# A change to a kernel

A Trainium2 kernel in raw Bass. Each change is traced through the code before it is run; then its result is given, and at the end why.

## The inputs

From the reference program:

~~~python
kernel_name = 'mk_hybrid_d1_jaxref_r8_02cb15'
~~~

The reference program's inputs, by name, type and shape:

~~~text
L0_attn_a_x: float32 [2, 1024, 256]
L0_attn_a_w_qkv: float32 [256, 288]
L0_attn_a_b_qkv: float32 [288]
L0_attn_a_w_fc: float32 [256, 256]
L0_attn_a_b_fc: float32 [256]
L0_attn_b_Wq: float32 [256, 256]
L0_attn_b_Wk: float32 [256, 256]
L0_attn_b_Wv: float32 [256, 256]
L0_attn_b_Wo: float32 [256, 256]
L0_ffn_w12: float32 [8, 256, 256]
L0_ffn_w3: float32 [8, 256, 128]
L0_ffn_router_w: float32 [8, 256]
L0_ffn_expert_bias: float32 [8]
L0_ffn_sw1: float32 [1024, 256]
L0_ffn_sw2: float32 [1024, 256]
L0_ffn_sw3: float32 [256, 1024]
~~~

## The kernel

This version passes the check below. Parts that the changes do not touch are left out, as marked.

~~~python
from contextlib import ExitStack
import numpy as np
import concourse.bass as bass
from concourse import mybir
F32 = mybir.dt.float32
F32R = mybir.dt.float32r
BF16 = mybir.dt.bfloat16
U16 = mybir.dt.uint16
U32 = mybir.dt.uint32
ACT = mybir.ActivationFunctionType
ALU = mybir.AluOpType
AX = mybir.AxisListType
NB, N, E = 2, 1024, 256
H, D = 16, 16
P = 128
T = NB * N
TT = T // P
CH = 512
NCH = T // CH
TC = CH // P
KE = E // P
G = H // 4
STEPS = NB * G
QT = N // P
HALF = QT // 2
NEXP = 8
SHARED = 8
UNITS = SHARED + NEXP
FS = SHARED * NCH
RING = 4
SPAIRS = (2 * T // P + NEXP) // 2
SLOTS = 2 * SPAIRS * P
GBUFS = 8
PLACE = (3, 0, 1, 2)
RPAIRS = 4
POOL_EXPERTS = 6
LATE = 2 * SHARED - RING
ITEMS = [(u, 0) for u in range(3)] + [(u, 1) for u in range(3)] + [(u, c) for u in range(3, SHARED) for c in (0, 1)] + \
        [(u, c) for u in range(SHARED) for c in (2, 3)]
OPENING = 3
RANK_AT, FIND_AT = 6, 13
ROUTE_BEHIND = {3: (0,), 4: (1,), 5: (2,), 6: (4, 5), 7: (6,), 13: (7,), 14: (8,), 15: (9,)}
FIND_BEHIND = {8: (0, 1, 2), 9: (3,), 10: (4,), 11: (5,), 12: (6,), 13: (7,)}
FIND = 10
UNIT_IN_ROUTED = 4
EXPERT_BEHIND = {12: 6, 14: 7}
COMBINE_BEHIND = [{18: 3, 19: 3, 20: 3, 21: 1, 22: 3, 23: 3, 24: 1, 25: 1, 26: 1, 27: 3, 28: 3, 29: 3, 30: 3, 31: 1},
                  {**{e: 3 for e in range(18, 28)}, 28: 2}]
STATS_BEHIND = {21: 0, 24: 1}
NORMAL_BEHIND = {25: 0, 26: 1}
TURNED = {27: 0, 28: 1}
ROOTS_BEHIND = 18
WIDTH = 3 * E
ROUTE = 2 * TT + 32
EPS = 1e-5
NEG = -1e30
ROWS = 96
ALIBI = 6
GATES = 16
FAR = -32768.0
# ... lines 61 to 68 stand in the diff
        if qt >= HALF:
            units += [(qt, 0, j, 1, CH, False) for j in range(4)]
        width = P * (qt % HALF + 1)
        share = min(4, CH // width)
        units += [(qt, qt // HALF, j, share, width, True) for j in range(0, 4, share)]
    return units
SU = score_units()
NSU = len(SU) + 1
FIRST_HALF = sum(qt < HALF for qt, *_ in SU)
BY_KEYS = [(kt, part) for kt in range(QT) for part in range(kt // HALF, 2)]
BY_HALVES = sorted(BY_KEYS, key=lambda quad: (quad[1], quad[0]))
NQ = len(BY_KEYS)
PIECES = 4 * NQ
HALF_PIECES = 4 * HALF
def quads(s):
    return BY_HALVES if s == 0 else BY_KEYS
def last_of(s, part):
    return max(n for n, (_, a) in enumerate(quads(s)) if a == part)
def queries(s, q):
    kt, part = quads(s)[q]
    return max(CH * part, P * kt), CH * (part + 1)
def quarter(s, q):
    kt, part = quads(s)[q]
    if s == 0 and part:
        return kt % 2, 1 - kt // 2 % 2
    return kt % 2, part
def last_quad(S, q):
    own, former = ([n for n in range(NQ) if quarter(t % STEPS, n) == quarter(S % STEPS, q)] for t in (S, S - 1))
    at = own.index(q)
    if at:
        return NQ * S + own[at - 1]
    return NQ * (S - 1) + former[-1] if S else None
def unit_base(S):
    return NSU * S - len(range(0, S, STEPS))
def units_behind_pieces(l, lead):
    work = np.array([[queries(s, n // 4)[1] - queries(s, n // 4)[0] + P for n in range(PIECES)] for s in range(STEPS)], float)
    at = (np.arange(STEPS)[:, None] + np.cumsum(work, 1) / work.sum(1)[:, None]).flatten()
    cost = np.array([share * width + P for _, _, _, share, width, _ in SU] + [4 * CH], float)
    through = np.cumsum(cost) / cost.sum()
    behind = [[] for _ in at]
    left = range(BEFORE_PIECES[l], len(SU))
    for i, u in enumerate(left):
        behind[(SECOND_AT[l] - 1) * i // len(left)].append((0, u))
    behind[SECOND_AT[l]] += [(1, 0), (0, NSU - 1)]
    for i in range(AHEAD[l]):
        behind[SECOND_AT[l] + (HALF_PIECES - SECOND_AT[l]) * i // AHEAD[l]].append((1, 1 + i))
    n = HALF_PIECES
    for u in range(1 + AHEAD[l], NSU):
        t = at[SECOND_AT[l]] + (SECOND_BY - at[SECOND_AT[l]]) * (u - AHEAD[l]) / (NSU - 1 - AHEAD[l])
        while at[n] < t - 1e-9:
            n += 1
        behind[n].append((1, u))
    for s in range(2, STEPS):
        for u, t in enumerate(s - 1 - lead + through):
            while at[n] < t - 1e-9 or u > 1 and n < PIECES - 1:
                n += 1
            behind[n].append((s, u))
    return behind
BEFORE_PIECES = (20, 31)
SECOND_AT = (HALF_PIECES - 1, 9)
SECOND_BY = 0.98
AHEAD = (8, 8)
UNITS_BEHIND = [units_behind_pieces(l, 0.2) for l in range(2)]
FC_BEHIND = {10 + 3 * t: t for t in range(QT)}
PV_LAG = 2
PV_BEHIND = 1
INVERT_AT, DIVIDE_BEHIND = (6, 27), (2, 4)
QKV = [[("kv", 0), ("q", 0), ("q", 1)],
       [("q", 0), ("q", 1), ("k", 0), ("k", 1), ("v", 0), ("v", 1)]]
SPLIT = [3, 4]
PBUFS = 6
QKV_ORDER = [[(c, m) for c in range(NCH) for m in range(3)],
             [(c, m) for c in range(NCH) for m in range(6)]]
TURN_BEHIND = {(1, 3): 2, (1, 5): 3}
UNITS_BEHIND_GROUP = {(2, 0): (0, 2), (2, 1): (2, 4), (2, 2): (4, 6), (2, 3): (6, 9), (2, 4): (9, 11), (2, 5): (11, 13),
                      (3, 0): (13, 16), (3, 1): (16, 19), (3, 2): (19, 22), (3, 3): (22, 25), (3, 4): (25, 28), (3, 5): (28, 31)}
FIRST_BEHIND = (2, 5)
def qkv_index(l, c, m):
    return (l and NCH * len(QKV[0])) + QKV_ORDER[l].index((c, m))
PART_KINDS = [QKV[l][m][0] for l in range(2) for _ in range(NCH) for m in range(SPLIT[l])]
# ... lines 149 to 152 left out
def split_index(l, c, m):
    return (l and NCH * SPLIT[0]) + SPLIT[l] * c + m
# ... lines 155 to 171 left out
def program(nc, x, w_a, b_a, fc_a, b_fc, w_b, fc_b, w_units, router, ebias, iota, consts, slopes, krows, out):
# ... lines 173 to 184 left out
    with ExitStack() as ctx:
# ... lines 186 to 279 left out
        bank = [st_ps[0][:, 0:CH], st_ps[0][:, CH:N], st_ps[1][:, 0:CH], st_ps[1][:, CH:N],
                o_ps[:, 0:CH], o_ps[:, CH:N], su_ps[0][:, :], su_ps[1][:, :]]
# ... lines 282 to 300 left out
        high_done, rest_done, mid_done, parts_done = (sem(n) for n in ("high_done", "rest_done", "mid_done", "parts_done"))
# ... lines 302 to 304 left out
        keys_in = [sem("keys_in0"), sem("keys_in1")]
# ... lines 306 to 369 left out
        def batch_parts_out(l, b, n):
            return 16 * len(range(n, split_index(l, NCH // NB * (b + 1), 0), PBUFS))
        block = ctx.enter_context(nc.Block())
        @block.sync
        def _(sp):
# ... lines 375 to 388 left out
            def send_parts(l, c):
                for m in range(SPLIT[l]):
                    kind, mt = QKV[l][m]
                    n = split_index(l, c, m)
# ... lines 393 to 423 left out
            def load_half(l, half):
                for m in range(SPLIT[l]):
                    n = split_index(l, half, m)
# ... lines 427 to 557 left out
        def _(pool):
# ... lines 559 to 678 left out
            last_parts(0, split_index(1, 0, 0))
# ... lines 680 to 687 left out
            y = split_index(1, 0, 0)
# ... lines 689 to 692 left out
            last_parts(y + 4, split_index(1, NCH, 0))
# ... lines 694 to 697 left out
        def _(pe):
# ... lines 699 to 701 left out
                    pe.wait_ge(h_done, FS - 5 + c)
                if p % 2 and c == 3:
                    pe.wait_ge(h_done, FS * (p // 2) + 2)
                for k in range(KE):
                    out_b, before = tr_bank(p, c, k)
                    if before is not None:
                        pe.wait_ge(xtl_done, KE * NCH * p + before + 1)
                    for t in range(TC):
                        last = pe.transpose(out_b[:, P * t:P * t + P], normal_rows(p, c)[:, t, P * k:P * k + P], ident)
                    last.then_inc(tr_done, 1)
            def qkv_group(l, c, m):
                kind, mt = QKV[l][m]
                tok = slice(CH * c, CH * c + CH)
                n = qkv_index(l, c, m)
                out_b = qkv_bank(n)
                if l and n >= qkv_index(1, 0, 3):
                    taken_c, taken_m = QKV_ORDER[1][n - qkv_index(1, 0, 0) - 3]
                    if taken_m < SPLIT[1]:
                        pe.wait_ge(rest_done, split_index(1, taken_c, taken_m) + 1)
                    else:
                        pe.wait_ge(values_taken, value_index(taken_c, taken_m) + 1)
                if l == 0:
                    wait(pe, rest_done, n - 3)
                    if n >= 4 and (n - 4) % 3 == 0:
                        pe.wait_ge(vc_done, (n - 4) // 3 + 1)
                if kind == "v":
                    for t in range(2):
                        tt = TC * c + 2 * mt + t
                        ts = slice(P * tt, P * tt + P)
                        last = split_product(pe, out_b[:, E * t:E * t + E], [
                            (xt_h[:, k, ts], xt_l[:, k, ts], wp_h[:, k, 2 * E:], wp_l[:, k, 2 * E:]) for k in range(KE)])
                else:
                    col = P * (m if l == 0 else {"q": 0, "k": 2}[kind] + mt)
                    last = split_product(pe, out_b, [
                        (wp_h[:, k, col:col + P], wp_l[:, k, col:col + P], xt_h[:, k, tok], xt_l[:, k, tok])
                        for k in range(KE)])
                last.then_inc(qkv_done, 1)
            def qkv_a():
                transpose_chunk(0, 0)
                for c in range(NCH):
                    if c == 0:
                        pe.wait_ge(w_split, 2)
                    pe.wait_ge(xtl_done, KE * (c + 1))
                    qkv_group(0, c, 0)
                    if c + 1 < NCH:
                        transpose_chunk(0, c + 1)
                    qkv_group(0, c, 1)
                    qkv_group(0, c, 2)
                    n = qkv_index(0, c, 0)
                    pe.wait_ge(kv_copied, c + 1)
                    pe.wait_ge(rest_done, split_index(0, c, 0) + 1)
                    for t in range(TC):
                        last = pe.transpose(bank[4 + n % 4][:, 32 * t:32 * t + 32],
                                            yb[0:32, c % 2, P * t:P * t + P], ident[0:32, 0:32])
                    last.then_inc(vt_done, 1)
            def qkv_b():
                pe.wait_ge(w_split, 6)
                pe.wait_ge(h_done, FS)
                for c, m in QKV_ORDER[1]:
                    if c >= 2 and m == 0:
                        pe.wait_ge(xtl_done, KE * (2 * NCH + c + 1))
                    qkv_group(1, c, m)
                    if (c, m) in TURN_BEHIND:
                        transpose_chunk(2, TURN_BEHIND[c, m])
                    for u in range(*UNITS_BEHIND_GROUP.get((c, m), (0, 0))):
                        query_major(1, 0, u)
                    if (c, m) == FIRST_BEHIND:
                        transpose_half(1, 0)
            def key_stack(l, s):
                return (lambda j: ks[:, s // G, 0, :]) if l == 0 else (lambda j: ks[:, s % SBANKS, j, :])
            def query_major(l, s, u):
                qt, half, j0, share, width, diagonal = SU[u]
                n = unit_base(step_no(l, s)) + u
                if s and u == 0:
                    pe.wait_ge(stk_in[s % SBANKS], stk_count(l, s))
                    if l == 0 and s == G:
                        pe.wait_ge(keys_in[1], 16 * (len(GROUPS) + 1))
                if s == 0 and u in (0, FIRST_HALF):
                    pe.wait_ge(half_in[u // FIRST_HALF], 16 * (2 * len(GROUPS) * (l + 1) + l))
                if s == 0 and u == 0:
                    pe.wait_ge(keys_in[0], 16 * (l + 1))
                    if l:
                        pe.wait_ge(xtl_done, KE * (2 * NCH + NCH))
                if l == 0 and s == 0 and u in (1, 2):
                    pe.wait_ge(rest_done, split_index(0, NCH - 1, u) + 1)
                out_b = bank[SU_BANKS[n % len(SU_BANKS)]]
                wait(pe, su_used, n - len(SU_BANKS) + 1)
                rows = ROWS + l * ALIBI
                for a in range(share):
                    c0 = a * width
                    last = pe.matmul(out_b[:, c0:c0 + width], query_columns(s, slice(0, rows), j0 + a, P * qt, P * qt + P),
                                     key_stack(l, s)(j0 + a)[0:rows, CH * half:CH * half + width],
                                     start=True, stop=not diagonal)
                    if diagonal:
                        last = pe.matmul(out_b[:, c0 + width - P:c0 + width], identb, mask_q, start=False, stop=True)
                last.then_inc(su_ready, 1)
            def transpose_half(l, half):
                S = step_no(l, 0)
                if half:
                    pe.wait_ge(mc_done, S + 1)
                else:
                    pe.wait_ge(su_used, unit_base(S) + FIRST_HALF)
                if l == 0 and half == 0:
                    pe.wait_ge(vc_done, NCH)
                if l and half == 0:
                    pe.wait_ge(xtl_done, KE * (2 * NCH + NCH))
                pe.transpose(bank[4 + half][0:16, 0:P], mab[:, 1, half, :, :].rearrange("p j t -> p (j t)"), ident).then_inc(turned_half, 1)
            def transpose_maxima(l, s):
                S = step_no(l, s)
                n = unit_base(S) + NSU - 1
                pe.wait_ge(mc_done, S + 1)
                pe.wait_ge(su_used, n - len(SU_BANKS) + 1)
                pe.transpose(bank[SU_BANKS[n % len(SU_BANKS)]][0:32, 0:P], mc[:, S % 2, :, :].rearrange("p j t -> p (j t)"), ident).then_inc(su_ready, 1)
            def key_major(l, s, q, j):
                n = PIECES * step_no(l, s) + 4 * q + j
                if s == 0 and q == 0 and j == 0:
                    pe.wait_ge(first_in, 16 * 3 * (l + 1))
                if j == 0 and q == 0 and gated_step(l, s):
                    pe.wait_ge(gates_in, 32)
                if j == 0 and q == (0 if s else HALF):
                    pe.wait_ge(max_in[s % SBANKS], max_count(l, s))
                wait(pe, p_ready, n - len(KM_BANKS) + 1)
                rows = ROWS + l * ALIBI + 3 + gated_step(l, s) * GATES
                kt, part = quads(s)[q]
                lo, hi = queries(s, q)
                diagonal = lo == P * kt and not masks_after(l, s)
                last = pe.matmul(bank[KM_BANKS[n % len(KM_BANKS)]][:, lo - CH * part:hi - CH * part], key_stack(l, s)(j)[0:rows, P * kt:P * kt + P],
                                 query_columns(s, slice(0, rows), j, lo, hi), start=True, stop=not diagonal)
                if diagonal:
                    last = pe.matmul(bank[KM_BANKS[n % len(KM_BANKS)]][:, lo - CH * part:lo - CH * part + P], identb, mask_k, start=False, stop=True)
                last.then_inc(st_ready, 1)
            def values(l, s, q):
                S = step_no(l, s)
                b, g = divmod(s, G)
                kt, part = quads(s)[q]
                if kt == 0:
                    wait(pe, ou_done, 2 * S - 1 + part)
                lo, hi = queries(s, q)
                if lo == P * kt and masks_after(l, s):
                    pe.wait_ge(masked, QT * mask_turn(l, s) + kt + 1)
                pe.wait_ge(p_ready, PIECES * S + 4 * q + 4)
                for j in range(4):
                    last = pe.matmul(o_ps[32 * j:32 * j + 32, lo:hi], vp[:, QT * b + kt, 4 * g + j if l else 4 * (g % 2), :],
                                     exponentials(s, q, lo, hi)[:, j, :], start=kt == 0,
                                     stop=kt == (QT if part else HALF) - 1)
                last.then_inc(pv_done, 1)
            def attention(l):
                if l == 0:
                    for u in range(BEFORE_PIECES[0]):
                        query_major(0, 0, u)
                        if u == FIRST_HALF + 1:
                            transpose_half(0, 0)
                else:
                    pe.wait_ge(rest_done, split_index(1, NCH - 1, SPLIT[1]))
                    pe.wait_ge(values_taken, value_index(NCH, 4))
                for n in range(PIECES * STEPS):
                    s, piece = divmod(n, PIECES)
                    q, j = divmod(piece, 4)
                    if n in (HALF_PIECES, PIECES):
                        for early in range(n // 4 - PV_LAG, n // 4):
                            values(l, 0, early)
                    key_major(l, s, q, j)
                    if j == PV_BEHIND and n // 4 >= PV_LAG and n // 4 not in [*range(HALF, HALF + PV_LAG), *range(NQ, NQ + PV_LAG)]:
                        values(l, *divmod(n // 4 - PV_LAG, NQ))
                    for ahead, u in UNITS_BEHIND[l][n]:
                        if u < len(SU):
                            query_major(l, ahead, u)
                        elif ahead:
# ... lines 870 to 1081 left out
        def _(act):
# ... lines 1083 to 1087 left out
            def qkv(l):
# ... lines 1089 to 1091 left out
                for c, m in QKV_ORDER[l]:
# ... lines 1093 to 1106 left out
                    else:
                        y = split_index(l, c, m)
# ... lines 1109 to 1123 left out
            def middle(y):
                act.wait_ge(rest_done, y + 1)
# ... lines 1126 to 1140 left out
            def attention(l):
# ... lines 1142 to 1145 left out
                for s in range(STEPS):
                    S = step_no(l, s)
                    for n in range(PIECES):
# ... lines 1149 to 1155 left out
                        act.activation(exponentials(s, q, lo, hi)[:, j, :], bank[KM_BANKS[i % len(KM_BANKS)]][:, lo - CH * part:hi - CH * part], ACT.Exp,
# ... lines 1157 to 1270 left out
        def _(dve):
# ... lines 1272 to 1298 left out
            def split(l, c, m):
                y = split_index(l, c, m)
# ... lines 1301 to 1305 left out
                if l == 0:
                    dve.scalar_tensor_tensor(yr[:, y % 2, :], src, bias_a[:, m:m + 1], high, ALU.add, ALU.subtract).then_inc(rest_done, 1)
                else:
                    dve.tensor_tensor(yr[:, y % 2, :], src, high, ALU.subtract).then_inc(rest_done, 1)
# ... lines 1310 to 1381 left out
            def maximum(l, s, u):
# ... lines 1383 to 1392 left out
                dve.tensor_reduce(to, bank[SU_BANKS[n % len(SU_BANKS)]][:, 0:share * width].rearrange("p (j k) -> p j k", j=share),
# ... lines 1394 to 1410 left out
            def maxima_parts(l, s):
# ... lines 1412 to 1417 left out
                negative_parts(bank[SU_BANKS[n % len(SU_BANKS)]][0:32, 0:P], slice(0, 32), a, su_used, n + 1, maxima_count(l, s, 0))
# ... lines 1419 to 1791 left out
~~~

## The check

Each version is built for the chip and then run in the instruction-level simulator with its race detector on. The run must end, and the outputs must be finite and agree with the reference within bounds. A version can fail by a data race, a semaphore race, a deadlock, NaN or inf, wrong values, a read of memory that it has not written, or a refusal by the build. The simulator fills memory that was never written with NaN and refuses most reads of bytes that still belong to an earlier tile. The race detector takes semaphore waits and drains, with what follows from them, as order. Queue order serves between TensorE's matmuls and transposes, except in the row-tile case below; on another engine it does not order a compute instruction's write after an earlier compute instruction's read, whatever the distance. It also counts as data races, when nothing orders them, two engines on one PSUM bank and 32-partition quadrant, reads included; two matmuls from different row tiles of one tiling mode into one bank and quadrant; and two Pool instructions in which different Q7 cores both read or both write the same 16 partitions, the cores being counted from each operand's start partition. A wait on an engine's compute instruction covers its earlier compute instructions. Most reads of SBUF or PSUM bytes last written under another tensor's name are refused, padding included.

## Change 1, to the kernel above

~~~diff
--- before.py
+++ after.py
@@ -61,8 +61,8 @@
 GROUPS = [(0, 3), (3, 2), (5, 1)]
 LOAD_BEHIND = [1, 9, 17]
 SBANKS = 3
-KM_BANKS = (0, 1, 2)
-SU_BANKS = (3, 6, 7)
+KM_BANKS = (0, 1, 2, 3)
+SU_BANKS = (6, 7)
 def score_units():
     units = []
     for qt in range(QT):
~~~

### Trace

1. The diff has one hunk, of two constants. `KM_BANKS` goes from (0, 1, 2) to (0, 1, 2, 3), so the key-major pieces rotate over four banks and gain `st_ps[1][:, CH:N]`. `SU_BANKS` goes from (3, 6, 7) to (6, 7), so score units rotate over `su_ps[0]` and `su_ps[1]` only. The semaphores whose thresholds move are `p_ready` and `su_used`, through the two `len(...)` expressions.

2. Pieces. `wait(pe, p_ready, n - len(KM_BANKS) + 1)` becomes n - 3. Piece 4 returns to bank 0 and waits for 1, so the exponential of piece 0 is done. Piece 3 takes bank 3 with no threshold. Piece 47 takes bank 3 and waits for 44, which covers piece 43. ACT reads `bank[KM_BANKS[i % len(KM_BANKS)]]`, so writer and reader agree as long as i counts pieces. Rotation among pieces closes.

3. Who held bank 3 before piece 3 of layer 0? Score units no longer go there. The body of `tr_bank` is left out, but `qkv_a` waits `xtl_done` at `KE * (c + 1)` up to c = 3 before its last groups, which covers the chunk transposes. Later, `values` waits `PIECES * S + 4 * q + 4` of `p_ready`, so PE has seen every exponential before it leaves a layer. Whether an omitted phase uses bank 3 by number, such as the one behind `FC_BEHIND`, cannot be told.

4. Units among themselves. `wait(pe, su_used, n - len(SU_BANKS) + 1)` becomes n - 1. Unit 2 returns to bank 6 and waits for 1, that is unit 0 consumed. Unit 3 returns to bank 7 and waits for 2. `maximum` reads with the same modulus, and so do `transpose_maxima` and `maxima_parts`.

5. Could two banks deadlock? Counting `SU`: qt 0 to 3 give 1 + 2 + 4 + 4 = 11, so `FIRST_HALF` is 11; the second half gives 16 + 11 = 27; `NSU` is 39. In layer 0 PE issues unit 12 before `transpose_half(0, 0)`. Unit 12 waits `su_used` at 11, exactly the units 0 to 10 that the half transpose needs anyway. Unit 38, the first of step 1, waits for 37 and precedes the second half transpose, which needs unit 37 too. These waits ask for nothing behind the transposes. The DVE order is left out, so no cycle is shown.

6. Who held banks 6 and 7 before the first units of layer 0? `qkv_a` puts its value transposes at `bank[4 + n % 4]` with n = `qkv_index(0, c, 0)`, after `rest_done` reaches that group's count. `wait(pe, rest_done, n - 3)` is likewise the reuse rule of a four-bank rotation. With three groups per chunk, chunk 3 has groups 9, 10, 11, in banks 5, 6, 7. `SPLIT[0]` is 3, so split index equals group index: group 10 is consumed at `rest_done` 11, group 11 at 12.

7. What guards the handover? The line is `if l == 0 and s == 0 and u in (1, 2):` with `pe.wait_ge(rest_done, split_index(0, NCH - 1, u) + 1)`. Unit 1 waits for 11, unit 2 for 12. Under the old tuple units 0, 1, 2 went to banks 3, 6, 7, an exact match. Now unit 0 goes to bank 6 with no such wait, and unit 1 goes to bank 7 waiting only for 11, although bank 7 is free at 12. The wait for 12 arrives at unit 2, after both writes.

8. Does another wait close this? `su_used` thresholds for n = 0 and 1 are -1 and 0, which hold nothing back. The last `rest_done` wait in `qkv_a` is `split_index(0, 3, 0) + 1` = 10; group 11's own was 8. `kv_copied` 4 concerns the m = 0 groups. Unit 0 waits `half_in[0]` at 96 and `keys_in[0]` at 16; the printed `load_half` indexes chunk `half`, so it loads chunk 0 here, while groups 10 and 11 belong to chunk 3. The bodies of those loads are partly omitted, but no printed line ties them to group 11. For unit 1 the only added threshold, 11, stops one short.

9. The other side of the pair is DVE's `scalar_tensor_tensor(yr[:, y % 2, :], src, ...)`, which reads the group and then increments `rest_done`. For y = 11 it reads bank 7 while unit 1 may start its matmul with `start=True` there. These are different engines, and both touch all 128 partitions. The Trainium skill's PSUM page says any two engines on one bank and quadrant collide and asks for a semaphore guard by bank. PE queue order does not order DVE's read.

10. Weighing: the unguarded reuse of banks 6 and 7 at the start of layer 0 comes first and rests on missing order rather than timing. Altered Q values are a possible consequence, but the detector should report the unordered PSUM pair before any output is compared. Expected result: a data race in PSUM. The remaining doubt is whether an omitted load wait supplies the order.

Verdict before the run: it fails with a data race (chance of passing: 5 in 100).

### Result

The version failed with a data race.

~~~text
PsumBankConflict: PSUM bank conflict (core 0): PE WRITE(su_ps0) and the earlier Activation READ(su_ps0) both use PSUM bank 6, partitions 0-31, and nothing orders them: the earlier instruction is Activation instruction #36 and engine PE is only synchronized with Activation instructions through #34.
Prior Instruction I-12282 : ACT Activation wait:S[parts_out4]>=16 out=[dt.bfloat16@hml_56_set+7168:[[9216, 128], [1, 512]]] in=[dt.float32@su_ps0_set:[[512, 128], [1, 512]], dt.float32@bias_a_set+1:[[3, 128], [1, 1]], 1, 0] func=ActivationFunctionType.Identity  update:S[high_done]++1
Current Instruction I-2007 :  PE Matmult wait:S[keys_in0]>=16 out=[dt.float32@su_ps0_set:[[512, 128], [1, 128]]] in=[dt.bfloat16@ks_74_set:[[12288, 96], [1, 128]], dt.bfloat16@qs_73_set:[[12288, 96], [1, 128]]] start_tensor_calc=True stop_tensor_calc=False tile_size=(128, 128) tile_position=(0, 0) 
~~~

## Trying a fix

Step 7 found it. The PE write with `keys_in0` >= 16 is unit 0; Activation #36, reading bank 6 with `bias_a` column 1, is group 10's high part. PE knows Activation only through #34. Units 0 and 1 need `rest_done` 11 and 12.

~~~diff
--- before.py
+++ after.py
@@ -783,6 +783,6 @@
                     if l:
                         pe.wait_ge(xtl_done, KE * (2 * NCH + NCH))
-                if l == 0 and s == 0 and u in (1, 2):
-                    pe.wait_ge(rest_done, split_index(0, NCH - 1, u) + 1)
+                if l == 0 and s == 0 and u in (0, 1):
+                    pe.wait_ge(rest_done, split_index(0, NCH - 1, u + 1) + 1)
                 out_b = bank[SU_BANKS[n % len(SU_BANKS)]]
                 wait(pe, su_used, n - len(SU_BANKS) + 1)
~~~

Unit 0 now waits for 11 and unit 1 for 12, so the DVE subtraction, which needs the high part Activation writes, has finished in each bank. All groups are issued before unit 0, so no new cycle is expected there. The larger risk is what the first race hid: a left-out DVE order that relied on three unit banks and deadlocks with two, or a left-out phase naming bank 3. That leaves the outcome open. Chance of passing: 62 in 100.

The patched version passed the check.

The run confirms that waits for `rest_done` 11 at unit 0 and 12 at unit 1 order the handover, and that two unit banks do not deadlock in the simulator; the patched version was not run on a chip. The patch cures the fault and keeps both rotations. It gives up the chance for units 0 and 1 to start before those counts. No run tested unit 1's wait alone.

## Why change 1 failed

Accesses by two engines to one PSUM bank and quadrant must be ordered, here by a semaphore wait: the message reports a pair that nothing orders, and the Trainium skill's PSUM page asks for a guard by bank and quadrant. Under `SU_BANKS = (3, 6, 7)` units 1 and 2 were the first in banks 6 and 7, and `u in (1, 2)` guarded them. One wait on `rest_done` covers both readers, since DVE's subtraction uses the `high` that ACT wrote.

On a chip an overlap raises a collision error and corrupts reads, and an earlier matmul overwrites unread projections. No chip run shows how often this happens (not run).

The trace in hindsight. The cause was reached; step 7 decided it, with step 8 excluding the other printed waits. Step 9 worked out the pair on bank 7, with DVE as the reader of group 11; the reported reader is an Activation instruction on bank 6. DVE's reads were unguarded too, but are not the reported pair. The numbers recount correctly, among them 11 and 27 score units, `NSU` of 39 and the thresholds 8, 10 and 96. The second place, unit 1 on bank 7 waiting for 11 instead of 12, is mended in the patched version. Steps 3 and 8 left omitted code open; the message settles that no load wait orders group 10's read, and the pass settles the four-bank piece rotation and the deadlock doubt of step 5 for the simulator.

To carry over. When a PSUM bank rotation is shortened or reordered, recompute which index first enters each bank and check that every handover wait keyed by literal index still guards the previous phase's readers, on all engines.
